# A change to a kernel

A Trainium2 kernel in raw Bass. Each change is traced through the code before it is run; then its result is given, and at the end why.

## The inputs

The reference program's inputs, by name, type and shape:

~~~text
L0_attn_x: float32 [2, 1024, 256]
L0_attn_Wqk: float32 [256, 256]
L0_attn_bqk: float32 [256]
L0_attn_Wv: float32 [256, 256]
L0_attn_bv: float32 [256]
L0_attn_Wu: float32 [256, 256]
L0_attn_bu: float32 [256]
L0_attn_Wo: float32 [256, 256]
L0_attn_bo: float32 [256]
L0_attn_ln_g: float32 [256]
L0_attn_ln_b: float32 [256]
L0_ffn_gate_w: float32 [8, 256]
L0_ffn_w1: float32 [8, 512, 256]
L0_ffn_w2: float32 [8, 256, 512]
L0_ffn_w3: float32 [8, 512, 256]
~~~

## The kernel

This version passes the check below. Parts that the changes do not touch are left out, as marked.

~~~python
import math
from contextlib import ExitStack
import concourse.bass as bass
from concourse import mybir
F32 = mybir.dt.float32
F16 = mybir.dt.float16
I32 = mybir.dt.int32
ALU = mybir.AluOpType
ACT = mybir.ActivationFunctionType
AX = mybir.AxisListType
P = 128
D = 256
KD = D // P
TOKENS = 2048
BATCHES = 2
TT = TOKENS // P
TB = TT // BATCHES
NP = TT // 2
HD = 16
E = 8
I = 512
IC = I // P
TOPK = 2
ST = TOPK * TOKENS // P + E - 1
PADS = ST - TOPK * TOKENS // P
WCOLS = 2 * KD * I + IC * D
W1, W3, W2 = 0, KD * I, 2 * KD * I
ROW = D + 2
AC = E + 4 * D
GATE, WU, WQ, WO = 0, E, E + D, E + 3 * D
SCALE = 64.0
K_SCALE = SCALE
V_SCALE = 2.0 * SCALE
KV_SCALE = 1.0 / K_SCALE
EPS = 1e-5
BIG = 1e30
CH = 4
NEWTON = 3
RSQRT_OPS = 2 + 3 * NEWTON
def build(nc, x, wattn, wexp, params, bias_rows, out):
    ctx = ExitStack()
    with ctx:
        def sb(name, shape, dt=F32):
            return ctx.enter_context(nc.sbuf_tensor(name, shape, dt))
        def psum(name):
            return ctx.enter_context(nc.psum_tensor(name, [P, 512], F32))
        def sem(name):
            return ctx.enter_context(nc.semaphore(name))
        def view(base, start, shape, dt=F32):
            n = 1
            for s in shape:
                n *= s
            words = n if dt != F16 else n // 2
            v = base[:, start:start + words]
            if dt != F32:
                v = v.bitcast(dt)
            if len(shape) == 2:
                v = v.rearrange("p (a b) -> p a b", b=shape[1])
            if len(shape) == 3:
                v = v.rearrange("p (a b c) -> p a b c", b=shape[1], c=shape[2])
            return v
        regions = sb("regions", [P, (E + 2) * WCOLS])
        w16 = regions[:, 0:E * WCOLS].bitcast(F16).rearrange("p (e h c) -> p e h c", e=E, h=2)
        attn32 = view(regions, 9 * WCOLS, [KD * AC])
        wa16 = sb("wa16", [P, 2, KD * AC], F16)
        area = sb("area", [P, TT * D])
# ... lines 67 to 81 left out
        before = sb("before", [P, E, E])
# ... lines 83 to 87 left out
        rstd = sb("rstd", [P, TT])
        m16 = sb("m16", [P, TT, E], F16)
        slot = sb("slot", [P, TOPK, TT], I32)
        gap_in = sb("gap_in", [P, TT])
        gate2 = sb("gate2", [P, TT])
        warm = sb("warm", [P, 1])
        padslot = sb("padslot", [P, PADS], I32)
        tile_expert = sb("tile_expert", [P, ST], I32)
        kv16 = sb("kv16", [P, BATCHES, 2, KD * P], F16)
        kvm = sb("kvm", [P, KD, P])
        log_scale = sb("log_scale", [P, 1])
        newton = sb("newton", [P, 2, TT])
        shift = sb("shift", [P, TT])
        kv32 = [view(area, 512 * r, [2 * D]) for r in range(CH)]
        krow = view(area, 2048, [CH, 2 * D], F16)
        vrow = view(area, 3072, [CH, 2 * D], F16)
        n32 = view(area, 512, [2, D])
        n16 = view(area, 1024, [2, 2 * D], F16)
        yT = view(area, 1536, [KD, 2 * P])
        z32 = view(area, 2048, [KD * 2 * P])
        z16 = view(area, 2560, [2, KD * 2 * P], F16)
        fin = view(area, 3072, [2, D])
        stats2 = view(area, 3584, [2, 6])
        mv2 = view(area, 3600, [2, 2])
        rstd2 = view(area, 3608, [2])
        stage = regions[:, E * WCOLS:(E + 2) * WCOLS]
        xg = [view(stage, 256 * r, [2 * KD, P], F16) for r in range(4)]
        meta = [view(stage, 1024 + 4 * r, [2]) for r in range(4)]
        s32 = [view(stage, 1040 + 512 * r, [I]) for r in range(2)]
        h32 = [view(stage, 2064 + 512 * r, [I]) for r in range(2)]
        h16 = [view(stage, 3088 + 512 * r, [2, I], F16) for r in range(2)]
        ysb = [view(stage, 4112 + 256 * r, [D]) for r in range(2)]
# ... lines 120 to 122 left out
        ps_qv, ps_kv = bank[2:4] + bank[6:8], bank[4:6]
# ... lines 124 to 127 left out
        slots = nc.dram_tensor("slots", [ST * P, ROW], F32, kind="Internal").ap()
# ... lines 129 to 144 left out
        w_scaled = sem("w_scaled")
        w_lo_pool = sem("w_lo_pool")
# ... lines 147 to 161 left out
        mask_ready = sem("mask_ready")
        ranks_done = sem("ranks_done")
        gate_ready = sem("gate_ready")
        slot_ready = sem("slot_ready")
        scattered1 = [sem(f"scattered1_{g}") for g in range(TT // CH)]
        pads_scattered = sem("pads_scattered")
        gate2_placed = sem("gate2_placed")
        scattered2 = sem("scattered2")
        base_written = sem("base_written")
        qv_done = sem("qv_done")
        exps_ready = sem("exps_ready")
        kv32_ready = sem("kv32_ready")
        kvh_ready = sem("kvh_ready")
        kvl_ready = sem("kvl_ready")
        kT_done = sem("kT_done")
        kv_mm = sem("kv_mm")
        kvm_ready = sem("kvm_ready")
        kv_hi = sem("kv_hi")
        kv_ready = sem("kv_ready")
        xg_loaded = [sem(f"xg_loaded{r}") for r in range(4)]
        meta_loaded = [sem(f"meta_loaded{r}") for r in range(4)]
        hT_done = [sem(f"hT_done{r}") for r in range(2)]
        a_done = sem("a_done")
        b_done = sem("b_done")
        s_ready = sem("s_ready")
        h_ready = sem("h_ready")
# ... lines 188 to 211 left out
        def wait(eng, semaphore, value):
            if not (isinstance(value, int) and value <= 0):
                eng.wait_ge(semaphore, value)
        def hold(eng, semaphore, value):
            eng.wait_ge(semaphore, value)
            eng.sem_inc(held, 1)
# ... lines 218 to 222 left out
        def loops(make):
            make(0, 0)
            return [(1, NP // BATCHES, 0), (NP // BATCHES, NP, 1)]
        block = ctx.enter_context(nc.Block())
        @block.sync
        def _(sp):
            sp.dma_start(view(area, 0, [CH, D]), x_tiles[:, 0:CH, :]).then_inc(x_first, 16)
            sp.dma_start(qv_bias[:], bias_rows[0:2 * D].unsqueeze(0)).then_inc(qv_bias_loaded, 16)
            sp.dma_start(view(area, CH * D, [TT - CH, D]), x_tiles[:, CH:TT, :]).then_inc(x_rest, 16)
            sp.dma_start(attn32, wattn).then_inc(attn_loaded, 16)
            sp.dma_start(par[:], params).then_inc(bias_loaded, 16)
            sp.dma_start(o_bias[:], bias_rows[2 * D:3 * D].partition_broadcast(P)).then_inc(bias_loaded, 16)
            def load_expert(e):
                sp.dma_start(regions[:, (e + 2) * WCOLS:(e + 3) * WCOLS], wexp[e]).then_inc(raw_loaded[e], 16)
            for e in range(E - 1):
                load_expert(e)
            sp.wait_ge(attn_lo, 1 + KD)
            load_expert(E - 1)
            for g in range(TT // CH):
                sp.wait_ge(kvl_ready, 2 * CH * (g + 1))
                sp.dma_start_transpose(kT[:, CH * g:CH * (g + 1), :, :].rearrange("p t c i -> p (t c) i"),
                                       krow[:, :, :].rearrange("p t d -> p (t d)")).then_inc(kT_done, 16)
                if g == 0:
                    sp.dma_start(out[0:TOKENS, :], x).then_inc(base_written, 16)
                    sp.wait_ge(consts_ready, 1)
                    sp.dma_start(out[TOKENS:TOKENS + P, :], padrow[:, 0:D]).then_inc(base_written, 16)
            for g in range(TT // CH):
                sp.wait_ge(scattered1[g], 16 * CH)
            sp.wait_ge(pads_scattered, 16 * PADS)
            sp.wait_ge(scattered2, 16 * TT)
            sp.wait_ge(w_lo, E - 2)
            def load_x(t, r, first=False):
                if not first:
                    hold(sp, b_done, t - 3)
                sp.dma_start_transpose(
                    xg[r], slots16[bass.ds(t, 1), :, 0:2 * D].rearrange("a p c -> (a p) c")
                ).then_inc(xg_loaded[r], 16)
            def slot_step(t, r, first=False, more=True):
                r2 = r % 2
                hold(sp, hl_ready, t + 1)
# ... lines 263 to 279 left out
            for t in range(4 * NP, ST):
                slot_step(t, t % 4, more=t + 3 < ST)
            sp.wait_ge(y_added, 16 * ST)
            sp.wait_ge(fin_added, 16 * NP)
        @block.gpsimd
        def _(pool):
# ... lines 286 to 292 left out
            g.iota(rev[:], pattern=[[-1, E]], base=E, channel_multiplier=0,
                   allow_small_or_imprecise_dtypes=True).then_inc(pool_const, 1)
            g.iota(step128[:], pattern=[[P, TT]], base=0, channel_multiplier=0,
                   allow_small_or_imprecise_dtypes=True).then_inc(pool_const, 1)
            g.iota(tile_no[:], pattern=[[1, ST]], base=0, channel_multiplier=0,
                   allow_small_or_imprecise_dtypes=True).then_inc(pool_const, 1)
            g.iota(pad_no[:], pattern=[[P, PADS]], base=0, channel_multiplier=1,
                   allow_small_or_imprecise_dtypes=True).then_inc(pool_const, 1)
            g.iota(xrow[:, :, D:D + 1].bitcast(I32), pattern=[[P, TT], [0, 1]], base=0,
                   channel_multiplier=1).then_inc(pool_const, 1)
            pool.wait_ge(pool_const, 11)
            g.affine_select(out=ident[:], in_=ident[:], compare_op=ALU.not_equal, fill=1.0, base=0,
                            pattern=[[-1, P]], channel_multiplier=1).then_inc(pool_const, 1)
# ... lines 306 to 312 left out
            g.iota(padrow[:, D:D + 1].bitcast(I32), pattern=[[0, 1]], base=TOKENS,
                   channel_multiplier=1).then_inc(pool_const, 1)
            pool.wait_ge(pool_const, 16)
            g.affine_select(out=blocks, in_=blocks, compare_op=ALU.is_ge, fill=0.0, base=HD - 1,
                            pattern=[[HD, P // HD], [0, HD]], channel_multiplier=-1).then_inc(consts_ready, 1)
            pool.wait_ge(qv_bias_loaded, 16)
            g.tensor_scalar(qv_bias[:, 0:D], qv_bias[:, 0:D], SCALE, SCALE, ALU.mult, ALU.add
                            ).then_inc(bias_scaled, 1)
            g.tensor_scalar(qv_bias[:, D:2 * D], qv_bias[:, D:2 * D], SCALE, None, ALU.mult
                            ).then_inc(bias_scaled, 1)
            pool.wait_ge(bias_hi, 1)
            g.tensor_tensor(qv_bias16[:, 1, :], qv_bias[:], qv_bias16[:, 0, :], ALU.subtract
                            ).then_inc(bias_lo, 1)
            for t in range(TT):
                pool.wait_ge(xh_ready, t + 1)
                g.tensor_tensor(xrow16[:, t, D:2 * D], xn32[:, t, :], xrow16[:, t, 0:D],
                                ALU.subtract).then_inc(xl_ready, 1)
            pool.wait_ge(w_scaled, 1)
            g.tensor_tensor(w16[:, 0, 1, :], regions[:, 2 * WCOLS:3 * WCOLS], w16[:, 0, 0, :],
                            ALU.subtract).then_inc(w_lo_pool, 1)
            def scatter(index, row):
                return g.indirect_dma_start(slots, bass.IndirectOffsetOnAxis(ap=index, axis=0), row, None)
            pool.wait_ge(slot_ready, 1)
            pool.wait_ge(xl_ready, TT)
            pool.wait_ge(gate_ready, 2)
            for t in range(TT):
                scatter(slot[:, 0, t:t + 1], xrow[:, t, :]).then_inc(scattered1[t // CH], 16)
            pool.wait_ge(slot_ready, 2)
            for c in range(PADS):
                scatter(padslot[:, c:c + 1], padrow[:]).then_inc(pads_scattered, 16)
            for c in range(TT // CH):
                pool.wait_ge(scattered1[c], 16 * CH)
                g.tensor_copy(xrow[:, CH * c:CH * (c + 1), D + 1:D + 2],
                              gate2[:, CH * c:CH * (c + 1)].unsqueeze(2)).then_inc(gate2_placed, 1)
                pool.wait_ge(gate2_placed, c + 1)
                for t in range(CH * c, CH * (c + 1)):
                    scatter(slot[:, 1, t:t + 1], xrow[:, t, :]).then_inc(scattered2, 16)
            def add_expert(t, r, r2):
                hold(pool, y_ready, t + 1)
                g.indirect_dma_start(out, bass.IndirectOffsetOnAxis(ap=meta[r][:, 0:1].bitcast(I32), axis=0),
                                     ysb[r2], None, compute_op=ALU.add).then_inc(y_added, 16)
                pool.wait_ge(y_added, 16 * (t + 1))
            def add_attention(p):
                hold(pool, fin_ready, p + 1)
                g.dma_start(out_pairs[:, bass.ds(p, 1), :, :].rearrange("p a j d -> p (a j) d"), fin,
                            accum_op=ALU.add).then_inc(fin_added, 16)
                pool.wait_ge(fin_added, 16 * (p + 1))
            def step(p, b):
                for r in range(4):
                    add_expert(4 * p + r, r, r % 2)
                add_attention(p)
            pool.wait_ge(base_written, 32)
            for lo, hi, b in loops(step):
                with pool.Fori(lo, hi) as p:
# ... lines 367 to 370 left out
        def _(act):
# ... lines 372 to 374 left out
            act.wait_ge(bias_scaled, 2)
            a.activation(qv_bias16[:, 0, :], qv_bias[:], ACT.Copy).then_inc(bias_hi, 1)
            def x_hi(t):
                act.wait_ge(xn_ready, t + 1)
                a.activation(xrow16[:, t, 0:D], xn32[:, t, :], ACT.Copy).then_inc(xh_ready, 1)
            def xT_out(t):
                act.wait_ge(x_turned, t + 1)
                a.activation(xT[:, t, :, :].rearrange("p c i -> p (c i)"), ps_x[t % CH][:],
                             ACT.Copy).then_inc(xT_act, 1)
            for t in range(CH):
                x_hi(t)
            for t in range(CH):
                xT_out(t)
            act.wait_ge(attn_loaded, 16)
            a.activation(wa16[:, 0, :], attn32, ACT.Copy, scale=SCALE).then_inc(attn_hi, 1)
            x_hi(CH)
            x_hi(CH + 1)
            x_hi(CH + 2)
            for t in range(CH, TT, 2):
                for more in (t + 3, t + 4):
                    if more < TT:
                        x_hi(more)
                xT_out(t)
            def raw(e):
                return regions[:, (e + 2) * WCOLS:(e + 3) * WCOLS]
            def hi(e):
                act.wait_ge(raw_loaded[e], 16)
                a.activation(w16[:, e, 0, :], raw(e), ACT.Copy, scale=SCALE).then_inc(w_hi, 1)
            hi(0)
            act.wait_ge(w_hi, 1)
            a.activation(raw(0), raw(0), ACT.Copy, scale=SCALE).then_inc(w_scaled, 1)
            act.wait_ge(gap_ready, 1)
            a.activation(gate2[:], gap_in[:], ACT.Exp, scale=1.0 / SCALE).then_inc(gexp_ready, 1)
            hi(1)
            def exps(i, first=False):
                for r in range(CH):
                    t = CH * i + r
                    act.wait_ge(qv_done, t + 1)
                    if not first:
                        act.wait_ge(kvl_ready, 2 * (t + 1 - CH))
                    a.activation(kv32[r][:, 0:D], ps_qv[r][:, 0:D], ACT.Exp, bias=log_scale[:, 0:1],
                                 scale=1.0 / SCALE).then_inc(exps_ready, 1)
                    a.activation(kv32[r][:, D:2 * D], ps_qv[r][:, D:2 * D], ACT.Tanh, scale=0.5 / SCALE
                                 ).then_inc(exps_ready, 1)
            def halves(i, first=False):
                if not first:
                    act.wait_ge(kT_done, 16 * i)
                for r in range(CH):
                    t = CH * i + r
                    act.wait_ge(kv32_ready, 2 * (t + 1))
                    if not first:
                        act.wait_ge(kv_mm, t + 1 - CH)
                    a.activation(krow[:, r, 0:D], kv32[r][:, 0:D], ACT.Copy, bias=-SCALE
                                 ).then_inc(kvh_ready, 1)
                    a.activation(vrow[:, r, 0:D], kv32[r][:, D:2 * D], ACT.Copy
                                 ).then_inc(kvh_ready, 1)
            def kv_halves(b):
                act.wait_ge(kvm_ready, 2 * (b + 1))
                a.activation(kv16[:, b, 0, :], kvm[:, :, :].rearrange("p c d -> p (c d)"), ACT.Copy
                             ).then_inc(kv_hi, 1)
            def u_out(p):
                act.wait_ge(u_done, p + 1)
                if p == 0:
                    act.wait_ge(bias_loaded, 32)
                for c in range(KD):
                    a.activation(uT[:, (p * KD + c) * 2 * P:(p * KD + c + 1) * 2 * P],
                                 ps_u[p % 2][:, c * 2 * P:(c + 1) * 2 * P], ACT.Identity,
                                 bias=par[:, 0, c:c + 1], scale=1.0 / SCALE).then_inc(uT_ready, 1)
            exps(0, first=True)
            act.wait_ge(w_lo_pool, 1)
            hi(2)
            halves(0, first=True)
            act.wait_ge(w_lo, 1)
            hi(3)
            exps(1)
            act.wait_ge(w_lo, 2)
            hi(4)
            u_out(0)
            u_out(1)
            halves(1)
            act.wait_ge(w_lo, 3)
            hi(5)
            exps(2)
            act.wait_ge(w_lo, 4)
            hi(6)
            u_out(2)
            u_out(3)
            halves(2)
            kv_halves(0)
            exps(3)
            act.wait_ge(w_lo, 5)
            hi(7)
            halves(3)
            for p in range(NP // 2, NP):
                u_out(p)
            a.activation(warm[:], log_scale[:], ACT.Silu).then_inc(warm_done, 1)
            kv_halves(1)
            def silu(t, r2):
                act.wait_ge(a_done, t + 1)
                wait(act, h_ready, t - 1)
                a.activation(s32[r2], ps_a[r2][:], ACT.Silu, scale=1.0 / SCALE).then_inc(s_ready, 1)
            def h_hi(t, r2, visit2):
                act.wait_ge(h_ready, t + 1)
                wait(act, hT_done[r2], 16 * visit2)
                a.activation(h16[r2][:, 0, :], h32[r2], ACT.Copy).then_inc(hh_ready, 1)
            def y_out(t, r, r2, visit):
                act.wait_ge(y_done, t + 1)
                act.wait_ge(meta_loaded[r], 16 * (visit + 1))
                wait(act, y_added, 16 * (t - 1))
                a.activation(ysb[r2], ps_y[r2][:, 0:D], ACT.Copy, scale=meta[r][:, 1:2]
                             ).then_inc(y_ready, 1)
            def u_gates(p):
                pair = uT[:, bass.ds(p * KD * 2 * P, KD * 2 * P)]
                if isinstance(p, int) and p == 0:
                    act.wait_ge(uT_ready, KD * NP)
                a.activation(pair, pair, ACT.Silu).then_inc(gates_ready, 1)
            def n_hi(p):
                act.wait_ge(n_ready, 2 * (p + 1))
                wait(act, nT_done, p)
                a.activation(n16[:, :, 0:D], n32, ACT.Copy).then_inc(nh_ready, 1)
            def y_norm(p):
                act.wait_ge(nT_done, p + 1)
                wait(act, z_ready, p)
                for c in range(KD):
                    a.activation(yT[:, c, :], ps_c0[:, c * 2 * P:(c + 1) * 2 * P], ACT.Identity,
                                 bias=par[:, 2, c:c + 1], scale=par[:, 1, c:c + 1]).then_inc(yT_ready, 1)
            def z_hi(p):
                act.wait_ge(z_ready, p + 1)
                wait(act, f_done, p)
                a.activation(z16[:, 0, :], z32, ACT.Copy).then_inc(zh_ready, 1)
            def step(p, b):
                t = 4 * p
# ... lines 507 to 536 left out
        def _(dve):
            v = nc.vector
            v.memset(log_scale[:], math.log(SCALE) - 1.0).then_inc(log_scale_set, 1)
            def rsqrt(y, var, ve, sq, eps, done, call):
                n = [RSQRT_OPS * call]
                def link(instruction):
                    n[0] = n[0] + 1
                    instruction.then_inc(done, 1)
                    dve.wait_ge(done, n[0])
# ... lines 546 to 552 left out
            def norm(t0, n, call):
                for t in range(t0, t0 + n):
                    v.bn_stats(stats[:, t, :], area[:, t * D:(t + 1) * D]).then_inc(st_done, 1)
                for t in range(t0, t0 + n):
                    dve.wait_ge(st_done, t + 1)
                    v.bn_aggr(mv[:, t, :], stats[:, t, :]).then_inc(mv_done, 1)
                dve.wait_ge(mv_done, t0 + n)
                rsqrt(rstd[:, t0:t0 + n], mv[:, t0:t0 + n, 1:2].rearrange("p t a -> p (t a)"),
                      newton[:, 0, t0:t0 + n], newton[:, 1, t0:t0 + n], EPS, rstd_done, call)
                v.scalar_tensor_tensor(shift[:, t0:t0 + n], mv[:, t0:t0 + n, 0:1].rearrange("p t a -> p (t a)"),
                                       -1.0, rstd[:, t0:t0 + n], ALU.mult, ALU.mult).then_inc(shift_ready, 1)
            def rows(t0, n):
                for t in range(t0, t0 + n):
                    v.tensor_scalar(xn32[:, t, :], area[:, t * D:(t + 1) * D], rstd[:, t:t + 1], shift[:, t:t + 1],
                                    ALU.mult, ALU.add).then_inc(xn_ready, 1)
            def attn_part(chunks, c0, c1):
                def cols(u):
                    return u.rearrange("p (k c) -> p k c", c=AC)[:, chunks, c0:c1]
                v.scalar_tensor_tensor(cols(wa16[:, 1, :]), cols(attn32), SCALE, cols(wa16[:, 0, :]),
                                       ALU.mult, ALU.subtract).then_inc(attn_lo, 1)
            dve.wait_ge(x_first, 16)
            norm(0, CH, 0)
# ... lines 575 to 589 left out
            def expert_lo(e):
                dve.wait_ge(w_hi, e + 1)
                v.scalar_tensor_tensor(w16[:, e, 1, :], regions[:, (e + 2) * WCOLS:(e + 3) * WCOLS], SCALE,
                                       w16[:, e, 0, :], ALU.mult, ALU.subtract).then_inc(w_lo, 1)
            at = [TT * D // 2]
            def tmp(shape):
                n = 1
                for s in shape:
                    n *= s
                at[0] += n
                return view(area, at[0] - n, shape)
            count = [0]
            def chain(instruction):
                count[0] += 1
                instruction.then_inc(route_step, 1)
                dve.wait_ge(route_step, count[0])
# ... lines 606 to 617 left out
            def per_tile(u):
                return u.unsqueeze(2).broadcast_to([P, TT, E])
            def per_expert(u):
                return u.unsqueeze(1).broadcast_to([P, TT, E])
# ... lines 622 to 630 left out
            chain(v.tensor_reduce(second, sc2, AX.X, ALU.max))
            v.tensor_tensor(gap_in[:], second, first, ALU.subtract).then_inc(gap_ready, 1)
            chain(v.tensor_tensor(hit2, sc2, per_tile(second), ALU.is_equal))
            chain(v.tensor_tensor(pick, hit2, per_expert(rev[:]), ALU.mult))
            chain(v.tensor_reduce(i2, pick, AX.X, ALU.max))
            chain(v.tensor_tensor(hit2, per_expert(rev[:]), per_tile(i2), ALU.is_equal))
            v.tensor_tensor(m16[:], hit1, hit2, ALU.add).then_inc(mask_ready, 1)
            dve.wait_ge(ranks_done, 1)
            total = ps_route[:, TT * E:TT * E + E]
# ... lines 640 to 663 left out
            chain(v.tensor_reduce(padn, padf, AX.X, ALU.add))
            v.tensor_tensor(padslot[:], padn, pad_no[:], ALU.add).then_inc(slot_ready, 1)
            chain(v.tensor_tensor(end, base, tiles, ALU.add))
            chain(v.tensor_tensor(expf, end[:, 0:E - 1].unsqueeze(1).broadcast_to([P, ST, E - 1]),
                                  tile_no[:].unsqueeze(2).broadcast_to([P, ST, E - 1]), ALU.is_le))
            chain(v.tensor_reduce(expn, expf, AX.X, ALU.add))
            v.tensor_copy(tile_expert[:], expn).then_inc(slot_ready, 1)
            def kv_maps(i):
                for r in range(CH):
                    t = CH * i + r
                    dve.wait_ge(exps_ready, 2 * (t + 1))
                    v.scalar_tensor_tensor(kv32[r][:, 0:D], kv32[r][:, 0:D], SCALE, ps_qv[r][:, 0:D],
                                           ALU.min, ALU.max).then_inc(kv32_ready, 1)
                    v.scalar_tensor_tensor(kv32[r][:, D:2 * D], kv32[r][:, D:2 * D], 1.0,
                                           ps_qv[r][:, D:2 * D], ALU.add, ALU.mult).then_inc(kv32_ready, 1)
            def kv_rows_lo(i):
                for r in range(CH):
                    t = CH * i + r
                    dve.wait_ge(kvh_ready, 2 * (t + 1))
                    v.scalar_tensor_tensor(krow[:, r, D:2 * D], kv32[r][:, 0:D], -SCALE,
                                           krow[:, r, 0:D], ALU.add, ALU.subtract).then_inc(kvl_ready, 1)
                    v.tensor_tensor(vrow[:, r, D:2 * D], kv32[r][:, D:2 * D],
                                    vrow[:, r, 0:D], ALU.subtract).then_inc(kvl_ready, 1)
            def kv_blocks(b):
                dve.wait_ge(kv_mm, TB * (b + 1))
                if b > 0:
                    dve.wait_ge(kv_ready, b)
                for c in range(KD):
                    v.tensor_tensor(kvm[:, c, :], ps_kv[c][:, 0:P], kv_mask[:], ALU.mult
                                    ).then_inc(kvm_ready, 1)
            def kv_lo(b):
                dve.wait_ge(kv_hi, b + 1)
                v.tensor_tensor(kv16[:, b, 1, :], kvm[:, :, :].rearrange("p c d -> p (c d)"),
                                kv16[:, b, 0, :], ALU.subtract).then_inc(kv_ready, 1)
            kv_maps(0)
            expert_lo(1)
            kv_rows_lo(0)
            expert_lo(2)
            kv_maps(1)
            expert_lo(3)
            kv_rows_lo(1)
            expert_lo(4)
            kv_maps(2)
            kv_blocks(0)
            expert_lo(5)
            kv_rows_lo(2)
            kv_lo(0)
            expert_lo(6)
            kv_maps(3)
            kv_rows_lo(3)
            expert_lo(7)
            kv_blocks(1)
            kv_lo(1)
            def h_mul(t, r2):
                dve.wait_ge(b_done, t + 1)
                dve.wait_ge(s_ready, t + 1)
                wait(dve, hh_ready, t - 1)
                v.scalar_tensor_tensor(h32[r2], ps_b[r2][:], 1.0 / SCALE, s32[r2],
                                       ALU.mult, ALU.mult).then_inc(h_ready, 1)
            def h_lo(t, r2):
                dve.wait_ge(hh_ready, t + 1)
                v.tensor_tensor(h16[r2][:, 1, :], h32[r2], h16[r2][:, 0, :], ALU.subtract
                                ).then_inc(hl_ready, 1)
            def center(p):
# ... lines 728 to 736 left out
                for j in range(2):
                    v.tensor_scalar(n32[:, j, :], ps_c1[:, j * D:(j + 1) * D], mv2[:, j, 0:1],
                                    rstd2[:, j:j + 1], ALU.subtract, ALU.mult).then_inc(n_ready, 1)
            def n_lo(p):
                dve.wait_ge(nh_ready, p + 1)
                v.tensor_tensor(n16[:, :, D:2 * D], n32, n16[:, :, 0:D], ALU.subtract
                                ).then_inc(nl_ready, 1)
            def z_mul(p):
                dve.wait_ge(yT_ready, 2 * (p + 1))
                dve.wait_ge(gates_ready, p + 1)
                v.tensor_tensor(z32, yT[:, :, :].rearrange("p c t -> p (c t)"),
                                uT[:, bass.ds(p * KD * 2 * P, KD * 2 * P)], ALU.mult).then_inc(z_ready, 1)
            def z_lo(p):
                dve.wait_ge(zh_ready, p + 1)
                v.tensor_tensor(z16[:, 1, :], z32, z16[:, 0, :], ALU.subtract).then_inc(zl_ready, 1)
            def finish(p):
                dve.wait_ge(f_done, p + 1)
                wait(dve, fin_added, 16 * p)
                v.scalar_tensor_tensor(fin, ps_c1[:, :].rearrange("p (j d) -> p j d", d=D), 1.0 / SCALE,
                                       o_bias[:].unsqueeze(1).broadcast_to([P, 2, D]),
                                       ALU.mult, ALU.add).then_inc(fin_ready, 1)
            def step(p, b):
                t = 4 * p
# ... lines 760 to 781 left out
        def _(pe):
            mm = nc.tensor.matmul
            PASSES = ((0, 0), (0, 1), (1, 0))
            def turn_x(t):
                pe.wait_ge(xl_ready, t + 1)
                if t >= CH:
                    wait_xT(t - CH)
                for c in range(2 * KD):
                    last = mm(ps_x[t % CH][:, c * P:(c + 1) * P], xrow16[:, t, c * P:(c + 1) * P], ident[:],
                              start=True, stop=True)
                last.then_inc(x_turned, 1)
            def wait_xT(t):
                if t > CH and t % 2 == 1:
                    pe.wait_ge(xT_dve, (t - CH + 1) // 2)
                else:
                    pe.wait_ge(xT_act, t + 1 if t < CH else CH + (t - CH) // 2 + 1)
            def score(t):
                wait_xT(t)
                for k in range(KD):
                    for n, (w, d) in enumerate(PASSES):
                        last = mm(ps_gate[:, t * E:(t + 1) * E], xT[:, t, KD * d + k, :],
                                  wa16[:, w, k * AC + GATE:k * AC + GATE + E],
                                  start=(k == 0 and n == 0), stop=(k == KD - 1 and n == 2))
                last.then_inc(scores_done, 1)
            pe.wait_ge(consts_ready, 1)
            for t in range(TT):
                turn_x(t)
                if t == CH + 2:
                    pe.wait_ge(attn_lo, 1)
                if t >= CH + 2:
                    score(t - CH - 2)
            for t in range(TT - CH - 2, TT):
                score(t)
            def qv(t):
                r = t % CH
                wait(pe, kv32_ready, 2 * (t + 1 - CH))
                for n in range(2):
                    mm(ps_qv[r][:], ones[0:1, :], qv_bias16[:, n, :], start=(n == 0), stop=False)
                for k in range(KD):
                    for n, (w, d) in enumerate(PASSES):
                        last = mm(ps_qv[r][:], xT[:, t, KD * d + k, :],
                                  wa16[:, w, k * AC + WQ:k * AC + WQ + 2 * D],
                                  start=False, stop=(k == KD - 1 and n == 2))
                last.then_inc(qv_done, 1)
            pe.wait_ge(attn_lo, 1 + KD)
            pe.wait_ge(bias_lo, 1)
            qv(0)
            pe.wait_ge(mask_ready, 1)
            mm(ps_route[:, 0:TT * E], strict[:], m16[:, :, :].rearrange("p t e -> p (t e)"),
               start=True, stop=False)
            for s in range(1, TT):
                mm(ps_route[:, s * E:TT * E], ones[:], m16[:, 0:TT - s, :].rearrange("p t e -> p (t e)"),
                   start=False, stop=(s == TT - 1))
            for s in range(TT):
                last = mm(ps_route[:, TT * E:TT * E + E], ones[:], m16[:, s, :],
                          start=(s == 0), stop=(s == TT - 1))
            last.then_inc(ranks_done, 1)
            def kv(t):
                r = t % CH
                start, stop = t % TB == 0, t % TB == TB - 1
                pe.wait_ge(kvl_ready, 2 * (t + 1))
                if t == TB:
                    pe.wait_ge(kvm_ready, KD)
                for c in range(KD):
                    for n, (w, d) in enumerate(PASSES):
                        last = mm(ps_kv[c][:, 0:P], krow[:, r, w * D + c * P:w * D + (c + 1) * P],
                                  vrow[:, r, d * D + c * P:d * D + (c + 1) * P],
                                  start=(start and n == 0), stop=(stop and n == 2), skip_group_check=True)
                last.then_inc(kv_mm, 1)
            for t in range(1, CH):
                qv(t)
            def u_proj(p):
                if p == 0:
                    pe.wait_ge(slot_ready, 3)
                if p >= 2:
                    pe.wait_ge(uT_ready, 2 * (p - 1))
                for c in range(KD):
                    for k in range(KD):
                        at = k * AC + WU + c * P
                        for n, (w, d) in enumerate(PASSES):
                            last = mm(ps_u[p % 2][:, c * 2 * P:(c + 1) * 2 * P].rearrange("p (j i) -> p j i", j=2),
                                      wa16[:, w, at:at + P], xT[:, 2 * p:2 * p + 2, KD * d + k, :],
                                      start=(k == 0 and n == 0), stop=(k == KD - 1 and n == 2))
                last.then_inc(u_done, 1)
            for g in range(TT // CH):
                if g + 1 < TT // CH:
                    for t in range(CH * (g + 1), CH * (g + 2)):
                        qv(t)
                for t in range(CH * g, CH * (g + 1)):
                    kv(t)
                u_proj(2 * g)
                u_proj(2 * g + 1)
            def expert_of(t):
                return pe.value_load(tile_expert[0:1, bass.ds(t, 1)], min_val=0, max_val=E - 1)
            def hidden(t, r, r2, visit):
                e = expert_of(t)
                pe.wait_ge(xg_loaded[r], 16 * (visit + 1))
                for bank_, col, done, taken in ((ps_a[r2], W1, a_done, s_ready), (ps_b[r2], W3, b_done, h_ready)):
                    wait(pe, taken, t - 1)
                    for k in range(KD):
                        at = col + k * I
                        for n, (w, d) in enumerate(PASSES):
                            last = mm(bank_[:], xg[r][:, KD * d + k, :],
                                      w16[:, bass.ds(e, 1), w, at:at + I].rearrange("p a c -> p (a c)"),
                                      start=(k == 0 and n == 0), stop=(k == KD - 1 and n == 2))
                    last.then_inc(done, 1)
            def down(t, r2, visit2):
                e = expert_of(t)
                pe.wait_ge(hT_done[r2], 16 * (visit2 + 1))
                wait(pe, y_ready, t - 1)
                for c in range(IC):
                    at = W2 + c * D
                    for n, (w, d) in enumerate(PASSES):
                        last = mm(ps_y[r2][:, 0:D], hT[r2][:, IC * d + c, :],
                                  w16[:, bass.ds(e, 1), w, at:at + D].rearrange("p a c -> p (a c)"),
                                  start=(c == 0 and n == 0), stop=(c == IC - 1 and n == 2))
                last.then_inc(y_done, 1)
            def q_kv(p, b):
                wait(pe, fin_ready, p)
                for j in range(2):
                    for c in range(KD):
                        for n, (w, d) in enumerate(PASSES):
                            last = mm(ps_c1[:, j * D + c * P:j * D + (c + 1) * P],
                                      kT[:, bass.ds(2 * p + j, 1), KD * d + c, :].rearrange("p a i -> p (a i)"),
                                      kv16[:, b, w, c * P:(c + 1) * P],
                                      start=(n == 0), stop=(n == 2))
                last.then_inc(o_done, 1)
            def turn(p):
                pe.wait_ge(nl_ready, p + 1)
                wait(pe, yT_ready, 2 * p)
                for c in range(KD):
                    for j in range(2):
                        for w in range(2):
                            last = mm(ps_c0[:, c * 2 * P + j * P:c * 2 * P + (j + 1) * P],
                                      n16[:, j, w * D + c * P:w * D + (c + 1) * P], ident[:],
                                      start=(w == 0), stop=(w == 1))
                last.then_inc(nT_done, 1)
            def project(p):
                pe.wait_ge(zl_ready, p + 1)
                for j in range(2):
                    for c in range(KD):
                        at = c * AC + WO
                        for n, (w, d) in enumerate(PASSES):
                            last = mm(ps_c1[:, j * D:(j + 1) * D],
                                      z16[:, d, c * 2 * P + j * P:c * 2 * P + (j + 1) * P],
                                      wa16[:, w, at:at + D],
                                      start=(c == 0 and n == 0), stop=(c == KD - 1 and n == 2))
                last.then_inc(f_done, 1)
            def step(p, b):
                t = 4 * p
# ... lines 932 to 935 left out
                else:
                    pe.wait_ge(kT_done, 16 * (TT // CH))
                    pe.wait_ge(kv_ready, BATCHES)
                q_kv(p, b)
                hidden(t + 1, 1, 1, p)
                if rest:
                    down(t - 1, 1, 2 * p - 1)
                hidden(t + 2, 2, 0, p)
                down(t, 0, 2 * p)
                if rest:
                    turn(p)
                hidden(t + 3, 3, 1, p)
                if not rest:
                    turn(p)
                down(t + 1, 1, 2 * p)
                project(p)
            pe.wait_ge(slot_ready, 3)
            pe.wait_ge(w_lo_pool, 1)
            pe.wait_ge(w_lo, E - 1)
            pe.wait_ge(uT_ready, 2 * NP)
            for lo, hi, b in loops(step):
                with pe.Fori(lo, hi) as p:
                    step(p, b)
            for t in range(4 * NP, ST):
                hidden(t, t % 4, t % 2, t // 4)
                down(t - 2, t % 2, (t - 2) // 2)
            for t in range(ST - 2, ST):
                down(t, t % 2, t // 2)
def kernel(**inputs):
    import numpy as np
    import concourse.bacc as bacc
    from concourse.bass_utils import run_bass_kernel_spmd
    def get(name):
        return np.ascontiguousarray(inputs["L0_" + name])
# ... lines 970 to 973 left out
    def chunks(w):
        e, k, m = w.shape
        return w.reshape(e, k // P, P, m).transpose(0, 2, 1, 3).reshape(e, P, k // P * m)
# ... lines 977 to 984 left out
    args = [nc.dram_tensor(n, a.shape, mybir.dt.from_np(a.dtype), kind="ExternalInput").ap()
            for n, a in arrays.items()]
    out = nc.dram_tensor("out", (TOKENS + P, D), F32, kind="ExternalOutput").ap()
# ... lines 988 to 991 left out
~~~

## The check

Each version is built for the chip and then run in the instruction-level simulator with its race detector on. The run must end, and the outputs must be finite and agree with the reference within bounds. A version can fail by a data race, a semaphore race, a deadlock, NaN or inf, wrong values, a read of memory that it has not written, or a refusal by the build. The simulator fills memory that was never written with NaN and refuses most reads of bytes that still belong to an earlier tile.

## Change 1, to the kernel above

~~~diff
--- before.py
+++ after.py
@@ -100,7 +100,6 @@
         shift = sb("shift", [P, TT])
         kv32 = [view(area, 512 * r, [2 * D]) for r in range(CH)]
         krow = view(area, 2048, [CH, 2 * D], F16)
-        vrow = view(area, 3072, [CH, 2 * D], F16)
         n32 = view(area, 512, [2, D])
         n16 = view(area, 1024, [2, 2 * D], F16)
         yT = view(area, 1536, [KD, 2 * P])
@@ -171,8 +170,8 @@
         qv_done = sem("qv_done")
         exps_ready = sem("exps_ready")
         kv32_ready = sem("kv32_ready")
-        kvh_ready = sem("kvh_ready")
-        kvl_ready = sem("kvl_ready")
+        kh_ready = sem("kh_ready")
+        kl_ready = sem("kl_ready")
         kT_done = sem("kT_done")
         kv_mm = sem("kv_mm")
         kvm_ready = sem("kvm_ready")
@@ -239,7 +238,7 @@
             sp.wait_ge(attn_lo, 1 + KD)
             load_expert(E - 1)
             for g in range(TT // CH):
-                sp.wait_ge(kvl_ready, 2 * CH * (g + 1))
+                sp.wait_ge(kl_ready, CH * (g + 1))
                 sp.dma_start_transpose(kT[:, CH * g:CH * (g + 1), :, :].rearrange("p t c i -> p (t c) i"),
                                        krow[:, :, :].rearrange("p t d -> p (t d)")).then_inc(kT_done, 16)
                 if g == 0:
@@ -327,9 +326,11 @@
                 pool.wait_ge(xh_ready, t + 1)
                 g.tensor_tensor(xrow16[:, t, D:2 * D], xn32[:, t, :], xrow16[:, t, 0:D],
                                 ALU.subtract).then_inc(xl_ready, 1)
-            pool.wait_ge(w_scaled, 1)
-            g.tensor_tensor(w16[:, 0, 1, :], regions[:, 2 * WCOLS:3 * WCOLS], w16[:, 0, 0, :],
-                            ALU.subtract).then_inc(w_lo_pool, 1)
+            for n in range(2):
+                part = slice(n * WCOLS // 2, (n + 1) * WCOLS // 2)
+                pool.wait_ge(w_scaled, n + 1)
+                g.tensor_tensor(w16[:, 0, 1, part], regions[:, 2 * WCOLS:3 * WCOLS][:, part],
+                                w16[:, 0, 0, part], ALU.subtract).then_inc(w_lo_pool, 1)
             def scatter(index, row):
                 return g.indirect_dma_start(slots, bass.IndirectOffsetOnAxis(ap=index, axis=0), row, None)
             pool.wait_ge(slot_ready, 1)
@@ -402,7 +403,9 @@
                 a.activation(w16[:, e, 0, :], raw(e), ACT.Copy, scale=SCALE).then_inc(w_hi, 1)
             hi(0)
             act.wait_ge(w_hi, 1)
-            a.activation(raw(0), raw(0), ACT.Copy, scale=SCALE).then_inc(w_scaled, 1)
+            for n in range(2):
+                part = raw(0)[:, n * WCOLS // 2:(n + 1) * WCOLS // 2]
+                a.activation(part, part, ACT.Copy, scale=SCALE).then_inc(w_scaled, 1)
             act.wait_ge(gap_ready, 1)
             a.activation(gate2[:], gap_in[:], ACT.Exp, scale=1.0 / SCALE).then_inc(gexp_ready, 1)
             hi(1)
@@ -411,7 +414,8 @@
                     t = CH * i + r
                     act.wait_ge(qv_done, t + 1)
                     if not first:
-                        act.wait_ge(kvl_ready, 2 * (t + 1 - CH))
+                        act.wait_ge(kl_ready, t + 1 - CH)
+                        act.wait_ge(kv_mm, t + 1 - CH)
                     a.activation(kv32[r][:, 0:D], ps_qv[r][:, 0:D], ACT.Exp, bias=log_scale[:, 0:1],
                                  scale=1.0 / SCALE).then_inc(exps_ready, 1)
                     a.activation(kv32[r][:, D:2 * D], ps_qv[r][:, D:2 * D], ACT.Tanh, scale=0.5 / SCALE
@@ -422,12 +426,11 @@
                 for r in range(CH):
                     t = CH * i + r
                     act.wait_ge(kv32_ready, 2 * (t + 1))
-                    if not first:
-                        act.wait_ge(kv_mm, t + 1 - CH)
                     a.activation(krow[:, r, 0:D], kv32[r][:, 0:D], ACT.Copy, bias=-SCALE
-                                 ).then_inc(kvh_ready, 1)
-                    a.activation(vrow[:, r, 0:D], kv32[r][:, D:2 * D], ACT.Copy
-                                 ).then_inc(kvh_ready, 1)
+                                 ).then_inc(kh_ready, 1)
+                    act.wait_ge(kh_ready, 2 * t + 1)
+                    a.activation(kv32[r][:, 0:D], kv32[r][:, 0:D], ACT.Copy, bias=-SCALE
+                                 ).then_inc(kh_ready, 1)
             def kv_halves(b):
                 act.wait_ge(kvm_ready, 2 * (b + 1))
                 a.activation(kv16[:, b, 0, :], kvm[:, :, :].rearrange("p c d -> p (c d)"), ACT.Copy
@@ -441,7 +444,7 @@
                                  ps_u[p % 2][:, c * 2 * P:(c + 1) * 2 * P], ACT.Identity,
                                  bias=par[:, 0, c:c + 1], scale=1.0 / SCALE).then_inc(uT_ready, 1)
             exps(0, first=True)
-            act.wait_ge(w_lo_pool, 1)
+            act.wait_ge(w_lo_pool, 2)
             hi(2)
             halves(0, first=True)
             act.wait_ge(w_lo, 1)
@@ -462,11 +465,13 @@
             halves(2)
             kv_halves(0)
             exps(3)
+            u_out(4)
+            u_out(5)
+            halves(3)
             act.wait_ge(w_lo, 5)
             hi(7)
-            halves(3)
-            for p in range(NP // 2, NP):
-                u_out(p)
+            u_out(6)
+            u_out(7)
             a.activation(warm[:], log_scale[:], ACT.Silu).then_inc(warm_done, 1)
             kv_halves(1)
             def silu(t, r2):
@@ -676,14 +681,12 @@
                                            ALU.min, ALU.max).then_inc(kv32_ready, 1)
                     v.scalar_tensor_tensor(kv32[r][:, D:2 * D], kv32[r][:, D:2 * D], 1.0,
                                            ps_qv[r][:, D:2 * D], ALU.add, ALU.mult).then_inc(kv32_ready, 1)
-            def kv_rows_lo(i):
+            def k_lo(i):
                 for r in range(CH):
                     t = CH * i + r
-                    dve.wait_ge(kvh_ready, 2 * (t + 1))
-                    v.scalar_tensor_tensor(krow[:, r, D:2 * D], kv32[r][:, 0:D], -SCALE,
-                                           krow[:, r, 0:D], ALU.add, ALU.subtract).then_inc(kvl_ready, 1)
-                    v.tensor_tensor(vrow[:, r, D:2 * D], kv32[r][:, D:2 * D],
-                                    vrow[:, r, 0:D], ALU.subtract).then_inc(kvl_ready, 1)
+                    dve.wait_ge(kh_ready, 2 * (t + 1))
+                    v.tensor_tensor(krow[:, r, D:2 * D], kv32[r][:, 0:D], krow[:, r, 0:D],
+                                    ALU.subtract).then_inc(kl_ready, 1)
             def kv_blocks(b):
                 dve.wait_ge(kv_mm, TB * (b + 1))
                 if b > 0:
@@ -697,20 +700,20 @@
                                 kv16[:, b, 0, :], ALU.subtract).then_inc(kv_ready, 1)
             kv_maps(0)
             expert_lo(1)
-            kv_rows_lo(0)
+            k_lo(0)
             expert_lo(2)
             kv_maps(1)
             expert_lo(3)
-            kv_rows_lo(1)
+            k_lo(1)
             expert_lo(4)
             kv_maps(2)
             kv_blocks(0)
             expert_lo(5)
-            kv_rows_lo(2)
+            k_lo(2)
             kv_lo(0)
             expert_lo(6)
             kv_maps(3)
-            kv_rows_lo(3)
+            k_lo(3)
             expert_lo(7)
             kv_blocks(1)
             kv_lo(1)
@@ -839,17 +842,15 @@
             def kv(t):
                 r = t % CH
                 start, stop = t % TB == 0, t % TB == TB - 1
-                pe.wait_ge(kvl_ready, 2 * (t + 1))
+                pe.wait_ge(kh_ready, 2 * (t + 1))
+                pe.wait_ge(kv32_ready, 2 * (t + 1))
                 if t == TB:
                     pe.wait_ge(kvm_ready, KD)
                 for c in range(KD):
-                    for n, (w, d) in enumerate(PASSES):
-                        last = mm(ps_kv[c][:, 0:P], krow[:, r, w * D + c * P:w * D + (c + 1) * P],
-                                  vrow[:, r, d * D + c * P:d * D + (c + 1) * P],
-                                  start=(start and n == 0), stop=(stop and n == 2), skip_group_check=True)
+                    last = mm(ps_kv[c][:, 0:P], kv32[r][:, c * P:(c + 1) * P],
+                              kv32[r][:, D + c * P:D + (c + 1) * P], start=start, stop=stop,
+                              skip_group_check=True)
                 last.then_inc(kv_mm, 1)
-            for t in range(1, CH):
-                qv(t)
             def u_proj(p):
                 if p == 0:
                     pe.wait_ge(slot_ready, 3)
@@ -864,13 +865,16 @@
                                       start=(k == 0 and n == 0), stop=(k == KD - 1 and n == 2))
                 last.then_inc(u_done, 1)
             for g in range(TT // CH):
-                if g + 1 < TT // CH:
-                    for t in range(CH * (g + 1), CH * (g + 2)):
-                        qv(t)
+                if g == TT // CH - 1:
+                    u_proj(2 * g)
+                    u_proj(2 * g + 1)
                 for t in range(CH * g, CH * (g + 1)):
                     kv(t)
-                u_proj(2 * g)
-                u_proj(2 * g + 1)
+                    if t + CH < TT:
+                        qv(t + CH)
+                if g < TT // CH - 1:
+                    u_proj(2 * g)
+                    u_proj(2 * g + 1)
             def expert_of(t):
                 return pe.value_load(tile_expert[0:1, bass.ds(t, 1)], min_val=0, max_val=E - 1)
             def hidden(t, r, r2, visit):
@@ -950,7 +954,7 @@
                 down(t + 1, 1, 2 * p)
                 project(p)
             pe.wait_ge(slot_ready, 3)
-            pe.wait_ge(w_lo_pool, 1)
+            pe.wait_ge(w_lo_pool, 2)
             pe.wait_ge(w_lo, E - 1)
             pe.wait_ge(uT_ready, 2 * NP)
             for lo, hi, b in loops(step):
~~~

### Trace

1. Hunks in order.
- The `vrow` view of `area` is removed.
- `kvh_ready`/`kvl_ready` become `kh_ready`/`kl_ready`.
- SP waits `kl_ready` at `CH * (g + 1)` before each transpose.
- Pool forms expert 0's low part in two halves, on `w_scaled` 1 and 2, and `w_lo_pool` reaches 2.
- ACT scales raw(0) in two halves.
- `exps` waits `kl_ready` and `kv_mm`.
- `halves` loses its `kv_mm` wait, writes `krow`, then rewrites the K half of `kv32[r]` in place.
- ACT waits `w_lo_pool` 2 before `hi(2)`, and moves `u_out(4..7)` around `halves(3)` and `hi(7)`.
- DVE replaces `kv_rows_lo` by `k_lo`.
- PE `kv` reads `kv32` in F32, one matmul per c into `ps_kv[c]`. The loop `for t in range(1, CH): qv(t)` is removed.
- The PE group loop interleaves `kv(t)` with `qv(t + CH)` and moves the last `u_proj` pair ahead.
- PE's final wait becomes `w_lo_pool` 2.

2. Names. `vrow` had its writers in `halves` and `kv_rows_lo` and its readers in `kv_rows_lo` and `kv`; all three are rewritten. The printed users of `kvh_ready` and `kvl_ready` (SP, ACT, DVE, PE) all change name. The partly left-out bodies (center, step, rsqrt, slot_step) belong to other stages, and nothing about them is assumed.

3. Do the expert 0 halves order correctly? WCOLS = 2·2·512 + 4·256 = 3072, so each part is 1536 columns. ACT waits `w_hi` 1, so `hi(0)` has read raw(0) before the scaling. Half 0 raises `w_scaled` to 1 and half 1 to 2, both from ACT, whose queue is strict FIFO in the Trainium skill's PSUM page. Pool reads half n after n+1. While Pool reads columns 0:1536, ACT writes 1536:3072, which are disjoint bytes. `w16[:, 2]` lies over raw(0), and `hi(2)` comes after `act.wait_ge(w_lo_pool, 2)`, so the overwrite is held until both reads are complete.

4. Is the in-place rewrite of `kv32` ordered? For t=0 the `krow` copy raises `kh_ready` to 1, ACT waits `2 * t + 1` = 1, then the second activation raises it to 2. For t=5 the wait is 11 and the pair ends at 12. DVE `k_lo` waits 2(t+1), so it sees the shifted K and the high half. The V half comes from `kv_maps`, whose second instruction makes `kv32_ready` 2(t+1), and PE `kv` waits for both counts. Reuse by `exps(1)` waits `kl_ready` t+1−CH and `kv_mm` t+1−CH, that is 1 and 1 for t=4. Both readers of `kv32[0]` are covered.

5. Are the new matmul operands legal? Both are F32 in SBUF, 128 partitions, 128 columns, with output `ps_kv[c][:, 0:P]` of 128 F32 in one bank. The language reference notes that matmul loads fp32 weights itself. Start is true at t=0 and t=8 for each c, and `ps_kv` holds two banks for c=0,1, so one start does not clear the other's bits. At t=8 `kvm_ready` 2 comes first, so the bank has been read. No refusal appears here.

6. Which trips issue `qv`? The printed PE code between `qv` and the group loop has no gap. The only earlier call is `qv(0)` after `pe.wait_ge(bias_lo, 1)`. The removed lines were

`for t in range(1, CH):` / `qv(t)`

with CH = 4, so they issued qv(1), qv(2), qv(3). The new loop at g=0 runs t=0..3: `kv(0)`, `qv(4)`, `kv(1)`, `qv(5)`, `kv(2)`, `qv(6)`, `kv(3)`, `qv(7)`. At g=1 it issues qv(8) to qv(11), at g=2 qv(12) to qv(15), and at g=3 `t + CH < TT` is false. The tiles issued are 0 and 4 to 15: thirteen, not sixteen. Does another line cover 1 to 3? The later PE functions (`u_proj`, `hidden`, `down`, `q_kv`, `turn`, `project`) do not raise `qv_done`; only `last.then_inc(qv_done, 1)` in `qv` does.

7. Follow the semaphores. After `qv(0)`, `qv_done` = 1. PE runs the rank matmuls, raises `ranks_done`, then enters g=0 (since TT // CH = 4, the early `u_proj` branch is skipped) and reaches `kv(0)`: `pe.wait_ge(kh_ready, 2)`. ACT in `exps(0, first=True)` passes r=0 on `qv_done` 1 and raises `exps_ready` to 2, then at r=1 meets `act.wait_ge(qv_done, 2)`. The value is 1. `kh_ready` is raised only in `halves`, and `halves(0)` stands after `exps(0)` on ACT. So ACT needs the second `qv` from PE, which stands behind `kv(0)`, and PE needs `kh_ready` 2 from ACT, which stands behind `exps(0)`. Neither can move.

8. Can anything else break the cycle? DVE handles r=0 in `kv_maps(0)`, then waits `exps_ready` 4 with 2 there. SP waits `kl_ready` 4 with 0. Pool may finish the expert 0 halves, its scatters and its `base_written` wait fails since SP has not passed its first transpose. None of them writes `qv_done` or `kh_ready`. In the old order qv(1..3) ran ahead of the first `kv`, which kept `qv_done` at 4 before PE waited.

9. Remaining places, assuming earlier trips had run. `u_proj(6)` waits `uT_ready` 10, met by `u_out(4)`, which ACT now issues before `halves(3)`; `u_proj(7)` waits 12, met by `u_out(5)`. That order alone holds no second cycle, so the moved `u_out` calls fit the moved `u_proj` pair.

10. Weighing: the steps before the stall show no unordered access and no illegal operand. The cycle of step 7 holds on every schedule, since both waits are fixed in program order on their queues. It precedes any output, so wrong values cannot come ahead of it. The forecast is that PE stops at `kv(0)` and ACT at `exps(0)` r=1, and the run hangs.

Verdict before the run: it deadlocks (chance of passing: 2 in 100).

### Result

The version deadlocked.

~~~text
DeadlockException: Deadlock detected!
simulate(): machine quiescent with 23 timeline(s) still parked — deadlock:
  core 0 I-1488: parked on SemWait { wait: SyncWait { sync_type: semaphore, id: 153, ant_name: Some("exps_ready"), wait_mode: sem_ge_imm, wait_value: Some(4), wait_reg: None }, receive_overhead_ns: 7 }
  core 0 I-2212: parked on SemWait { wait: SyncWait { sync_type: semaphore, id: 155, ant_name: Some("kh_ready"), wait_mode: sem_ge_imm, wait_value: Some(2), wait_reg: None }, receive_overhead_ns: 12 }
  core 0 I-506: parked on SemWait { wait: SyncWait { sync_type: semaphore, id: 151, ant_name: Some("base_written"), wait_mode: sem_ge_imm, wait_value: Some(32), wait_reg: None }, receive_overhead_ns: 8 }
[cut]
~~~

## Trying a fix

Steps 6 and 7 found this fault: I-1488 is parked on `exps_ready` 4 and I-2212 on `kh_ready` 2, because `qv(1)` to `qv(3)` are never issued. I-506's `base_written` 32 follows; the rest is cut. With ACT's order kept, a repair must issue these three tiles before `kv(0)`.

~~~diff
--- before.py
+++ after.py
@@ -852,4 +852,6 @@
                               skip_group_check=True)
                 last.then_inc(kv_mm, 1)
+            for t in range(1, CH):
+                qv(t)
             def u_proj(p):
                 if p == 0:
~~~

The patch brings `qv_done` to 4 before `kv(0)`, so ACT can finish `exps(0)` and reach `halves(0)`. The group loop then issues tiles 4 to 15, each once, after `kv32_ready` frees its bank. The last `u_proj` pair needs `uT_ready` 10 and 12, which `u_out(4)` and `u_out(5)` supply before `halves(3)`. The remaining risk is a fault in the F32 `kv` or the moved calls that the stall hid; the counts read as consistent, so a pass is likely. Chance of passing: 90 in 100.

The patched version passed the check.

The run confirms that the three calls end the stall and that no second fault lay behind it in the simulator; the patched version was not run on a chip. The patch cures the fault and adds no order beyond need, since `kv(0)` waits on counts that follow `exps(0)`. It gives up nothing of the change. Directly after `qv(0)` would likely serve too, but bank assignments are left out. The moved hunks passed together, none tested alone.

## Why change 1 failed

The deciding rule comes from the code: each queue runs in program order, and a count can rise only through the instructions that raise it. A wait is lost when an increment it needs is issued nowhere, or stands behind another wait that depends on it. Both hold here: the changed code raises `qv_done` to 13 at most while `exps(3)` waits for up to 16, and the second increment, from `qv(4)`, stands behind `kv(0)`, where the run stops first. ACT's own wait on `qv_done` is not among the uncut message lines; it is read from the code, and the DVE and PE waits shown agree with it. Before the change the three `qv` calls stood ahead of the first `kv`, so ACT was supplied before PE waited on it. A chip would hang too: the Trainium skill's page on hangs names unsatisfiable semaphore waits as a cause. That is not run.

The trace in hindsight. Steps 6 and 7 decided it, and both hold: the count of `qv` calls, and the PE and ACT waits that close on each other.

The pass of the patched version bears out the conclusions of steps 3, 4, 5 and 9 for the simulator: the halves, the in-place rewrite, the F32 operands and the moved `u_out` calls. The deciding steps rest on printed lines; step 8's "may" for Pool's scatters leans on left-out lines, since no printed line raises `gate_ready` or the first `slot_ready`.

To carry over. When a diff deletes a loop of producer calls and re-issues the calls inside a later loop, list which indices each version issues, and check that every index is still issued and that none now stands behind a wait that can only be met after that call has run.
